# A change to a kernel

A Trainium2 kernel in raw Bass. Each change is traced through the code before it is run; then its result is given, and at the end why.

## The inputs

From the reference program:

~~~python
kernel_name = 'mk_xattn_ffn_d1_seqx_r8_259e78'
~~~

The reference program's inputs, by name, type and shape:

~~~text
x: float32 [4, 512, 128]
ctx_1024: float32 [4, 32, 128]
L0_xattn_Wq: float32 [128, 128]
L0_xattn_Wkv: float32 [128, 256]
L0_xattn_Wout: float32 [128, 128]
L0_xattn_bout: float32 [128]
L0_ffn_slot_query: float32 [1, 16, 128]
L0_ffn_d_Wq: float32 [128, 128]
L0_ffn_d_Wk: float32 [128, 128]
L0_ffn_d_Wv: float32 [128, 128]
L0_ffn_d_Wo: float32 [128, 128]
L0_ffn_d_bq: float32 [128]
L0_ffn_d_bk: float32 [128]
L0_ffn_d_bv: float32 [128]
L0_ffn_d_bo: float32 [128]
L0_ffn_c_Wq: float32 [128, 128]
L0_ffn_c_Wk: float32 [128, 128]
L0_ffn_c_Wv: float32 [128, 128]
L0_ffn_c_Wo: float32 [128, 128]
L0_ffn_c_bq: float32 [128]
L0_ffn_c_bk: float32 [128]
L0_ffn_c_bv: float32 [128]
L0_ffn_c_bo: float32 [128]
L0_ffn_e_ln_g: float32 [16, 128]
L0_ffn_e_ln_b: float32 [16, 128]
L0_ffn_e_W1: float32 [16, 128, 512]
L0_ffn_e_b1: float32 [16, 512]
L0_ffn_e_Wg: float32 [16, 128, 512]
L0_ffn_e_bg: float32 [16, 512]
L0_ffn_e_W2: float32 [16, 512, 128]
L0_ffn_e_b2: float32 [16, 128]
~~~

## The kernel

This version passes the check below. Parts that the changes do not touch are left out, as marked.

~~~python
from contextlib import ExitStack
import concourse.bass as bass
from concourse import mybir
F32 = mybir.dt.float32
BF16 = mybir.dt.bfloat16
ALU = mybir.AluOpType
ACT = mybir.ActivationFunctionType
AX = mybir.AxisListType
P = 128
B = 4
T = 512
NT = T // P
D = 128
H = 16
DH = D // H
MEM = 32
KEYS = MEM + T
S = 16
F = 512
FC = F // P
EPS = 1e-5
SCALE = DH ** -0.5
BIG = -1.0e30
HG = 4
NGB = H // HG
NGROUPS = B * NGB
LEAD = 2
TICKS = 14
UNITS = 12
Q_TERMS = [0, 0, 1, 1, 2, 0]
K_TERMS = [0, 1, 0, 1, 0, 2]
SHIFT_ROW = 2 * DH * len(Q_TERMS)
SLOTS = NGROUPS + 2
A_STATS, A_RSTD, A_NORM, A_T, A_Q, A_K, A_V, A_VLAST = 0, 2, 4, 8, 10, 14, 28, 30
A_END = A_VLAST + 3
SLOT_QUERY_SLOT, SLOT_QUERY_TICK = 1, 7
FOLD_SLOT, FOLD_TICK = 4, 9
MAX_TICK, SHIFT_TICK = 1, 4
PV_TICKS = (2, 5, 8, 11, 12)
P_TOK, P_ATT, P_OUT, P_STATS, P_RSTD, P_NORM, P_T = (2, 5, 8, 11), 14, 17, 18, 20, 22, 26
P_SD, P_VD, P_QC, P_PT, P_PV, P_SUM = (29, 33), 37, 39, (41, 44), (46, 49), 52
P_END = P_SUM + 2
READ = 1
KEY_TILES = [(P * j, max(0, P * j - MEM)) for j in range(NT)] + [(KEYS - P, T - MEM)]
KT = len(KEY_TILES)
COLS = [T - q for _, q in KEY_TILES]
AT = [0, 0, 0, COLS[2], COLS[2] + COLS[3]]
SCORE_UNITS = [(3, (0,)), (0, (0, 1)), (2, (0,)), (1, (0,)), (3, (1,)), (1, (1,)), (2, (1,)),
               (3, (2,)), (1, (2,)), (0, (2, 3)), (2, (2,)), (3, (3,)), (1, (3,)), (2, (3,))]
def projection_step(slot, tick):
    slot, tick = slot + tick // TICKS, tick % TICKS
    b, step = (slot + 1) // NGB + 1, (slot + 1) % NGB * TICKS + tick
    if slot < -1 or b >= B or (b == 1 and step < A_K):
        return None, -1
    return b, step
def finish_step(slot, tick):
    slot, tick = slot + tick // TICKS, tick % TICKS
    at = slot - NGB - 1
    return (at // NGB, at % NGB * TICKS + tick) if at >= 0 and at // NGB < B - 1 else (None, -1)
PROJ_USES = {A_T: "xnT", A_Q: "q", A_K: "k", A_V: "v", A_VLAST: "vlast"}
# ... lines 61 to 79 left out
def finish_uses(b, n):
    for at, what in ((P_TOK, "tok"), (P_PT, "pT"), (P_PV, "pv"), (P_SD, "sd")):
        if n in at:
            return [(b, what, at.index(n))]
    one = {P_ATT: "att", P_OUT: "out", P_T: "xn2T", P_QC: "qc", P_VD: "vd", P_SUM: "sum"}
    return [(b, one[n])] if n in one else []
AREA0, AREA1 = count_uses()
CAUSAL_MADE = 6
CONSTS_MADE = CAUSAL_MADE + 7 + P // S
FILL = {P_ATT: 5, P_OUT: 2, P_STATS: 3, P_T: 16}
POOL_PAIRS = 2 * B - 2
def program(nc, i, out):
    with ExitStack() as ctx:
        def sb(name, shape, dt=F32):
            return ctx.enter_context(nc.sbuf_tensor(name, shape, dt))
        def ps(name, shape, dt=F32):
            return ctx.enter_context(nc.psum_tensor(name, shape, dt))
        def sem(name):
            return ctx.enter_context(nc.semaphore(name))
        score_bank = [ps(f"score_bank{n}", [P, 512]) for n in range(3)]
        scoreT_bank = [ps(f"scoreT_bank{n}", [P, 512]) for n in range(2)]
# ... lines 101 to 143 left out
        qp = sb("qp", [P, 3, T], BF16)
        kp = sb("kp", [P, 3, KEYS], BF16)
        kmem = sb("kmem", [P, 3, B * MEM], BF16)
        res = sb("res", [P, T])
        resk = sb("resk", [P, T])
        q_stack = [sb(f"q_stack{n}", [P, H // 2, T], BF16) for n in range(2)]
        k_stack = [sb(f"k_stack{n}", [P, H, KEYS], BF16) for n in range(2)]
# ... lines 151 to 155 left out
        probs = [sb(f"probs{n}", [P, UNITS, 512]) for n in range(2)]
# ... lines 157 to 228 left out
         max_chain, scoreT_ready, exp_done, diag_done, pv_done, oT_copied, shift_row, slotq_done, qd_done,
         x_plus, stats2_done, rstd2_done, vare2_done, norm2_done, rden_done, sd_chain, sd_exp, od_done, sum_copied,
         o_chain, o_pool, hT_copied, hT_zeroed, oh_ready, kzero_done, x_b, tile_stats, tile_stats2, v_zero, q_zeroed, sd_recip, att_done, attT_done, x_added, xn2T_done, qc_done, kdT_done, vd_done, pdT_done, ad_done, c_summing, cols_done, up_ready, silu_in, silu_done, uv_done, uvT_ready, uvT_copied, y_ready, y_copied,
         yT_ready, o2_done, kcT_ready, kcT_copied, kheads_done, vheads_done, vo_ready, vo_copied, c_scored, c_reduced,
         c_shifted, c_exped, c_summed, c_normed, c_transposed, c_copied, c_mixed, mix_copied, last_y_done, y_done) = (s[n] for n in names)
        out_sent = [sem(f"out_sent{n}") for n in range(2)]
        stack_init = sem("stack_init")
        q_stacked = [sem(f"q_stacked{b}") for b in range(B)]
        k_stacked = [sem(f"k_stacked{b}") for b in range(B)]
        shift_in = [sem(f"shift_in{n}") for n in range(2)]
        NQ_DMA = [16 * (len(Q_TERMS) + (b >= 2)) for b in range(B)]
        ROWS_DMA = 16 * 6
        LATE_DMA = 16 * 12
        NK_DMA = 16 * (2 * len(K_TERMS))
        def wait_area(eng, sem_drained, n):
            if n:
                eng.wait_ge(sem_drained, n)
        def unit_of_scores(group, k):
            return SCORE_UNITS[k]
        def scores_cols(tile):
            return min(MEM + P * (tile + 1), 512)
        def projection_bank(b, name):
            first = {"xnT": scoreT_bank[0], "k": score_bank[0], "v": score_bank[1], "vlast": score_bank[2]}
            return first.get(name, area0) if b == 0 else area0
        finish_banks = [area1, *score_bank, *scoreT_bank]
        bank_of, previous, last_in = {}, {}, {}
        for name, n in AREA1.items():
            k = 0 if name[0] < B - 1 else (n - AREA1[(B - 1, "tok", 0)]) % len(finish_banks)
            bank_of[name], previous[name] = finish_banks[k], last_in.get(k)
            last_in[k] = name
        def read(name):
            b, what = name[0], name[1]
            if what == "tok":
                return att_done, NT * b + name[2] + 1
            if what in ("sd", "pT", "pv"):
                return {"sd": sd_exp, "pT": pdT_done, "pv": od_done}[what], 2 * b + name[2] + 1
            return {"att": attT_done, "out": x_added, "xn2T": xn2T_done, "qc": qc_done,
                    "vd": vd_done, "sum": ad_done}[what], b + 1
        c_banks = [*score_bank, pv_bank]
        block = ctx.enter_context(nc.Block())
        @block.sync
        def _(sp):
            sp.dma_start(x[:, 0, :, :], i["x"][0].rearrange("(t p) d -> p t d", p=P)).then_inc(x_in0, 16)
            sp.dma_start(ctx_in[:, :], i["ctx_1024"].rearrange("b m d -> (b m) d")).then_inc(ctx_in_sem, 16)
            sp.dma_start(wq[:, :], i["L0_xattn_Wq"]).then_inc(attn_w_in, 16)
            sp.dma_start(wkv[:, :], i["L0_xattn_Wkv"]).then_inc(attn_w_in, 16)
            def stack_q(b, part):
                for t in range(len(Q_TERMS)):
                    if Q_TERMS[t] == part:
                        sp.dma_start(q_stack[b % 2][2 * DH * t:2 * DH * (t + 1), :, :],
                                     qp[:, part, :]).then_inc(q_stacked[b], 16)
            def stack_k(b, part):
                for t in range(len(K_TERMS)):
                    if K_TERMS[t] == part:
                        for g in range(2):
                            row = 2 * DH * t + DH * g
                            sp.dma_start(k_stack[b % 2][row:row + DH, g::2, :],
                                         kp[64 * g:64 * (g + 1), part, :]).then_inc(k_stacked[b], 16)
            def stack_sequence(b):
                if b < 2:
                    sp.wait_ge(kzero_done, 2 * (b + 1))
                    sp.wait_ge(consts, 1)
                    for g in range(2):
                        sp.dma_start(k_stack[b][SHIFT_ROW + 2 * g:SHIFT_ROW + 2 * g + 2, g::2, :],
                                     one_rows[:, :]).then_inc(stack_init, 16)
                else:
                    sp.wait_ge(scoreT_ready, UNITS * NGB * (b - 1))
                    sp.wait_ge(consts, 4)
                    sp.dma_start(q_stack[b % 2][SHIFT_ROW:SHIFT_ROW + 4, :, :], zero_rows[:, :]).then_inc(q_stacked[b], 16)
                for part, (s_q, n_q, s_k, n_k) in enumerate((
                        (q_first, b + 1, k_first, b + 1),
                        (q_second, 2 * b + 1, q_second, 2 * b + 2),
                        (q_third, 2 * b + 1, q_third, 2 * b + 2))):
                    sp.wait_ge(s_q, n_q)
                    stack_q(b, part)
                    if part == 0:
                        sp.wait_ge(mem_copied, b + 1)
                    sp.wait_ge(s_k, n_k)
                    stack_k(b, part)
            def shift_rows(group):
                sp.wait_ge(area0_drained, AREA0[("shift", group)] + 1)
                b, gl = divmod(group, NGB)
                sp.dma_start(q_stack[b % 2][SHIFT_ROW:SHIFT_ROW + 4, 2 * gl:2 * gl + 2, :],
                             shiftT[group % 2][:, :]).then_inc(shift_in[group % 2], 16)
            for b in range(1, B):
                sp.dma_start(x[:, b, :, :], i["x"][b].rearrange("(t p) d -> p t d", p=P)).then_inc(x_in1, 16)
            stack_sequence(0)
            for slot in range(-LEAD, NGROUPS):
# ... lines 317 to 345 left out
                elif slot >= 12:
                    if slot == 12:
                        sp.wait_ge(scoreT_ready, UNITS * 12)
                    for e in range(3 * (slot - 12), 3 * (slot - 12) + 3):
                        sp.dma_start(wg[e], i["L0_ffn_e_Wg"][e]).then_inc(wg_in, 16)
            sp.wait_ge(scoreT_ready, UNITS * NGROUPS)
            for e in range(12, S):
                sp.dma_start(w1[e], i["L0_ffn_e_W1"][e]).then_inc(w1_in, 16)
                sp.dma_start(wg[e], i["L0_ffn_e_Wg"][e]).then_inc(wg_in, 16)
            for dst, name in ((bg_rows, "L0_ffn_e_bg"), (b1_rows, "L0_ffn_e_b1")):
                if name == "L0_ffn_e_b1":
                    sp.wait_ge(pv_done, NGROUPS)
                    for e in range(S):
                        sp.dma_start(w2[e], i["L0_ffn_e_W2"][e].rearrange("(p c) d -> p c d", c=FC)).then_inc(w2_in, 16)
# ... lines 360 to 374 left out
        def _(pool):
            made = [0]
            def const(ins):
                made[0] += 1
                ins.then_inc(pool_const, 1)
                pool.wait_ge(pool_const, made[0])
            const(nc.gpsimd.memset(mhalf[:, :], -0.5))
            const(nc.gpsimd.memset(ident[:, :], 0.0))
            const(nc.gpsimd.affine_select(out=ident[:, :], in_=ident[:, :], compare_op=ALU.not_equal, fill=1.0,
                                          base=0, pattern=[[-1, P]], channel_multiplier=1))
            def rstd_of(n, done_stats, v, mvs, r, s_v, s_r):
                pool.wait_ge(done_stats, n + 1)
                nc.gpsimd.tensor_scalar(v, mvs, EPS, None, ALU.add).then_inc(s_v, 1)
                pool.wait_ge(s_v, n + 1)
                nc.gpsimd.tensor_tensor(r, v, mhalf[:, :], ALU.pow).then_inc(s_r, 1)
            def cut(n, parts, left, s_stacked):
                if s_stacked is not None:
                    pool.wait_ge(s_stacked[0], s_stacked[1])
                pool.wait_ge(q_second, n + 1)
                nc.gpsimd.tensor_tensor(parts[2], left, parts[1], ALU.subtract).then_inc(q_third, 1)
            def cut_q(b):
                cut(2 * b, (None, qp[:, 1, :], qp[:, 2, :]), res[:, :],
                    (q_stacked[b - 1], NQ_DMA[b - 1]) if b else None)
            def cut_k(b):
                if b:
                    copy_memory(b)
                stacked = (k_stacked[b - 1], NK_DMA) if b else None
                cut(2 * b + 1, (None, kp[:, 1, MEM:], kp[:, 2, MEM:]), resk[:, :], stacked)
            def copy_memory(b):
                pool.wait_ge(kmem_part, 4)
                if b:
                    pool.wait_ge(k_stacked[b - 1], NK_DMA)
                nc.gpsimd.tensor_copy(kp[:, :, 0:MEM], kmem[:, :, MEM * b:MEM * (b + 1)]).then_inc(mem_copied, 1)
            def diagonal(group, n):
                pr = probs[group % 2]
                pool.wait_ge(exp_done, UNITS * group + HG * (n + 1))
                for j in ((0,), (1,), (2, 3, 4))[n]:
                    first_key, first_query = KEY_TILES[j]
                    ahead = first_query - (first_key - MEM)
                    v = pr[:, HG * n:HG * (n + 1), AT[j]:AT[j] + P - ahead]
                    ins = nc.gpsimd.affine_select(out=v, in_=v, compare_op=ALU.is_ge, fill=0.0, base=ahead,
                                                  pattern=[[0, HG], [1, P - ahead]], channel_multiplier=-1)
                ins.then_inc(diag_done, 1)
            def add_row(n, b, row, normalised):
                pool.wait_ge(normalised, b + 1)
                xb = x[:, b, :, :]
                nc.gpsimd.tensor_tensor(xb, xb, row[:, :].unsqueeze(1).broadcast_to([P, NT, D]),
                                        ALU.add).then_inc(n, 1)
            zeros = k0.bitcast(mybir.dt.uint32)
            nc.gpsimd.memset(zeros[:, zeros.shape[1] // 2:], 0).then_inc(kzero_done, 1)
            rstd_of(0, stats_done, vare[:, :], mv[:, :, 1], rstd[:, :], vare_done, rstd_done)
            const(nc.gpsimd.tensor_copy(identb[:, :], ident[:, :]))
            const(nc.gpsimd.memset(causal[:, :], 0.0))
            const(nc.gpsimd.affine_select(out=causal[:, :], in_=causal[:, :], compare_op=ALU.is_ge, fill=BIG,
                                          base=0, pattern=[[-1, P]], channel_multiplier=1))
            assert made[0] == CAUSAL_MADE
            copy_memory(0)
            nc.gpsimd.memset(k1.bitcast(mybir.dt.uint32), 0).then_inc(kzero_done, 2)
            cut_q(0)
            cut_k(0)
            rstd_of(1, stats_done, vare[:, :], mv[:, :, 1], rstd[:, :], vare_done, rstd_done)
            const(nc.gpsimd.memset(head_of[:, :], 1.0))
            const(nc.gpsimd.affine_select(out=head_of[:, :], in_=head_of[:, :], compare_op=ALU.is_ge, fill=0.0,
                                          base=0, pattern=[[-DH, H]], channel_multiplier=1))
            const(nc.gpsimd.affine_select(out=head_of[:, :], in_=head_of[:, :], compare_op=ALU.is_ge, fill=0.0,
                                          base=DH - 1, pattern=[[DH, H]], channel_multiplier=-1))
            const(nc.gpsimd.memset(slot_head[:, :, :], 1.0))
            const(nc.gpsimd.affine_select(out=slot_head[:, :, :], in_=slot_head[:, :, :], compare_op=ALU.is_ge,
                                          fill=0.0, base=0, pattern=[[P, 2], [-S, H]], channel_multiplier=1))
            const(nc.gpsimd.affine_select(out=slot_head[:, :, :], in_=slot_head[:, :, :], compare_op=ALU.is_ge,
# ... lines 445 to 451 left out
            def slot_queries():
                pool.wait_ge(area0_drained, AREA0["slotq"] + 1)
                nc.gpsimd.tensor_tensor(qd_heads[:, :, :], qdT[:, :].unsqueeze(1).broadcast_to([P, H, S]),
                                    head_of[:, :].unsqueeze(2).broadcast_to([P, H, S]), ALU.mult).then_inc(slotq_done, 1)
            for slot in range(-LEAD, SLOTS):
                for tick in range(TICKS):
                    if (slot, tick) == (-1, 0):
                        pool.wait_ge(bout_in, 16)
                        add_row(x_b, 0, bout_row, norm_done)
                    if (slot, tick) == (SLOT_QUERY_SLOT, SLOT_QUERY_TICK + 2):
                        slot_queries()
                    if (slot, tick) == (NGB, 0):
                        pool.wait_ge(rows_in, ROWS_DMA)
                        nc.gpsimd.tensor_tensor(slot_rows[:, :], slot_rows[:, :], dbo_row[:, :],
                                                ALU.add).then_inc(o_pool, 1)
# ... lines 467 to 483 left out
            add_row(x_plus, B - 1, cbo_row, norm2_done)
            pool.wait_ge(o_chain, 3)
            nc.gpsimd.tensor_scalar(vare[0:B * S, 0:1], o_mv[:, 1:2], EPS, None, ALU.add).then_inc(o_pool, 1)
            pool.wait_ge(o_pool, 2)
            nc.gpsimd.tensor_tensor(rstd[0:B * S, 0:1], vare[0:B * S, 0:1], mhalf[0:B * S, 0:1],
                                    ALU.pow).then_inc(o_pool, 1)
            pool.wait_ge(kcT_copied, 2)
            for b in range(B):
                nc.gpsimd.tensor_tensor(vc_heads[:, b, :, :], vcT[:, b, :].unsqueeze(1).broadcast_to([P, H, S]),
                                        head_of[:, :].unsqueeze(2).broadcast_to([P, H, S]),
                                        ALU.mult).then_inc(vheads_done, 1)
            def add_residual(pair):
                b, half = divmod(pair, 2)
                pool.wait_ge(mix_copied, pair + 1)
                yp = y[:, pair % 2, :, :]
                nc.gpsimd.tensor_tensor(yp, yp, x[:, b, 2 * half:2 * half + 2, :], ALU.add).then_inc(y_done, 1)
            for pair in range(2 * B):
                pool.wait_ge(c_summed, pair + 1)
                if pair >= 2:
                    pool.wait_ge(c_transposed, pair - 1)
                nc.gpsimd.tensor_tensor(c_prob[pair % 2].rearrange("p (a s) -> p a s", s=S),
                                        c_exp[pair % 3].rearrange("p (a s) -> p a s", s=S),
# ... lines 506 to 512 left out
        def _(act):
# ... lines 514 to 523 left out
            def slot_queries():
                act.wait_ge(area0_filled, AREA0["slotT"] + 1)
                nc.scalar.activation(slotsT[:, :], area0[:, 0:S], ACT.Copy).then_inc(area0_drained, 1)
                act.wait_ge(area0_filled, AREA0["slotq"] + 1)
                nc.scalar.activation(qdT[:, :], area0[:, 0:S], ACT.Identity,
                                     bias=db["q"][:, 0:1]).then_inc(area0_drained, 1)
            def fold_queries():
                act.wait_ge(area0_filled, AREA0["wkT"] + 1)
                nc.scalar.activation(wkT, area0[:, 0:D], ACT.Copy).then_inc(area0_drained, 1)
                act.wait_ge(area0_filled, AREA0["fold"] + 1)
                nc.scalar.activation(key_bias[:, :], area0[:, 2 * P:2 * P + 2], ACT.Copy).then_inc(fold_copied, 1)
                nc.scalar.activation(qd_fold[:, :], area0[:, 0:2 * P], ACT.Copy).then_inc(area0_drained, 1)
            def project(b, step):
                if step == A_T + READ:
                    act.wait_ge(area0_filled, AREA0[(b, "xnT")] + 1)
                    nc.scalar.activation(xnT[:, 0:MEM], ctxT[:, b, :], ACT.Copy).then_inc(ctx_placed, 1)
                    nc.scalar.activation(xnT[:, MEM:], projection_bank(b, "xnT")[:, :], ACT.Copy).then_inc(area0_drained, 1)
                if step == A_Q + READ:
                    act.wait_ge(area0_filled, AREA0[(b, "q")] + 1)
                    if b:
                        act.wait_ge(q_stacked[b - 1], NQ_DMA[b - 1])
                    nc.scalar.activation(qp[:, 0, :], area0[:, :], ACT.Copy).then_inc(q_first, 1)
                if step == A_Q + 3:
                    act.wait_ge(res_done, 2 * b + 1)
                    nc.scalar.activation(qp[:, 1, :], res[:, :], ACT.Copy).then_inc(q_second, 1)
                if step == A_K + READ:
                    act.wait_ge(area0_filled, AREA0[(b, "k")] + 1)
                    if b:
                        act.wait_ge(k_stacked[b - 1], NK_DMA)
                    nc.scalar.activation(kp[:, 0, MEM:], projection_bank(b, "k")[:, :], ACT.Copy).then_inc(k_first, 1)
                if step == A_K + 3:
                    act.wait_ge(res_done, 2 * b + 2)
                    nc.scalar.activation(kp[:, 1, MEM:], resk[:, :], ACT.Copy).then_inc(q_second, 1)
                if step == A_V + READ:
                    act.wait_ge(area0_filled, AREA0[(b, "v")] + 1)
                    if b < 2:
                        act.wait_ge(consts, (2, 4)[b])
                    if b >= 2:
# ... lines 562 to 589 left out
                if n in P_PT:
                    act.wait_ge(area1_filled, act_waits)
                    nc.scalar.activation(pdT[:, P_PT.index(n), :], bank[:, :], ACT.Copy).then_inc(pdT_done, 1)
            def exp_unit(group, u):
                m = UNITS * group + u
                act.wait_ge(scoreT_ready, m + 1)
                if u == 0 and group >= 2:
                    act.wait_ge(pv_done, group - 1)
                cols = (COLS[0], COLS[1], AT[4] + COLS[4])[u // HG]
                nc.scalar.activation(probs[group % 2][:, u, 0:cols], scoreT_bank[m % 2][:, 0:cols], ACT.Exp,
                                     scale=SCALE).then_inc(exp_done, 1)
            def copy_oT(group):
                act.wait_ge(pv_done, group + 1)
                b, gl = divmod(group, NGB)
                if b:
                    act.wait_ge(area1_filled, AREA1[(b - 1, "tok", NT - 1)] + 1)
                nc.scalar.activation(oT[:, gl, :], pv_bank[:, :], ACT.Copy).then_inc(oT_copied, 1)
            for step in range(A_END):
                project(0, step)
# ... lines 609 to 635 left out
            def copy_uvT(g):
                act.wait_ge(uvT_ready, g + 1)
                if g >= 2:
                    act.wait_ge(y_ready, g - 1)
                nc.scalar.activation(uvT[g % 2], scoreT_bank[g % 2][:, :], ACT.Copy).then_inc(uvT_copied, 1)
            def silu(n):
                act.wait_ge(silu_in, n + 1)
                t = (ub, gb)[n % 2][n // 2 % 2]
                nc.scalar.activation(t, t, ACT.Silu).then_inc(silu_done, 1)
# ... lines 645 to 655 left out
            def c_exponentiate(pair):
                act.wait_ge(c_shifted, pair + 1)
                nc.scalar.activation(c_exp[pair % 3], c_exp[pair % 3], ACT.Exp, scale=SCALE).then_inc(c_exped, 1)
            def c_copy(pair):
                act.wait_ge(c_transposed, pair + 1)
                if pair >= 2:
                    act.wait_ge(c_mixed, pair - 1)
                nc.scalar.activation(c_probT[pair % 2], scoreT_bank[pair % 2][:, :], ACT.Copy).then_inc(c_copied, 1)
            def mix_copy(pair):
                act.wait_ge(c_mixed, pair + 1)
                if pair >= 2:
                    act.wait_ge(out_sent[pair % 2], 16 * (pair // 2))
                nc.scalar.activation(y[:, pair % 2, :, :].rearrange("p t d -> p (t d)"),
                                     (area0, area1)[pair % 2][:, 0:2 * D], ACT.Copy).then_inc(mix_copied, 1)
# ... lines 670 to 686 left out
        def _(pe):
            wv = wkv[:, D:2 * D]
            shift_bank = area0[:, :].bitcast(BF16)
            def use0(name):
                if AREA0[name]:
                    pe.wait_ge(area0_drained, AREA0[name])
            def use1(name):
                if previous[name] is not None:
                    pe.wait_ge(*read(previous[name]))
# ... lines 696 to 701 left out
            def slot_queries():
                pe.wait_ge(slot_w_in, 16 * 4)
                use0("slotT")
                nc.tensor.transpose(area0[:, 0:S], slots[:, :], ident[0:S, 0:S]).then_inc(area0_filled, 1)
                use0("slotq")
                nc.tensor.matmul(area0[:, 0:S], dw["q"][:, :], slotsT[:, :], start=True,
                                 stop=True).then_inc(area0_filled, 1)
            def fold_queries():
                pe.wait_ge(late_w_in, LATE_DMA)
                pe.wait_ge(slotq_done, 1)
                use0("wkT")
                nc.tensor.transpose(area0[:, 0:D], dw["k"][:, :], ident[:, :]).then_inc(area0_filled, 1)
                use0("fold")
                queries = qd_heads[:, :, :].rearrange("p h s -> p (h s)")
                nc.tensor.matmul(area0[:, 0:2 * P], wkT, queries, start=True, stop=True)
                for c in range(2):
                    mm = nc.tensor.matmul(area0[:, 2 * P + c:2 * P + c + 1], queries[:, P * c:P * (c + 1)],
                                          db["k"][:, 0:1], start=True, stop=True)
                mm.then_inc(area0_filled, 1)
            def project(b, step):
# ... lines 722 to 730 left out
                if step == A_Q:
                    nc.tensor.matmul(bank[:, :], wq_cols[:, :], xnT[:, MEM:], start=True, stop=True).then_inc(area0_filled, 1)
                if step == A_K:
                    nc.tensor.matmul(bank[:, :], wk_cols[:, :], xnT[:, MEM:], start=True, stop=True).then_inc(area0_filled, 1)
                if step == A_V:
                    for t in range(NT):
                        mm = nc.tensor.matmul(bank[:, P * t:P * (t + 1)], xnT[:, P * t:P * (t + 1)], wv,
                                              start=True, stop=True)
                    mm.then_inc(area0_filled, 1)
                if step == A_VLAST:
                    nc.tensor.matmul(bank[:, 0:D], xnT[:, KEYS - P:KEYS], wv, start=True, stop=True).then_inc(area0_filled, 1)
            def score_unit(group, k):
                n = TICKS * group + k
                b, gl = divmod(group, NGB)
                tile, heads = unit_of_scores(group, k)
                if k == 0 and gl == 0:
                    pe.wait_ge(q_stacked[b], NQ_DMA[b])
                    pe.wait_ge(k_stacked[b], NK_DMA)
                    if b < 2:
                        pe.wait_ge(stack_init, 32 * (b + 1))
                        pe.wait_ge(q_zeroed, b + 1)
                    if b == 0:
                        pe.wait_ge(pool_const, CAUSAL_MADE)
                        pe.wait_ge(area0_drained, AREA0[(0, "vlast")] + 1)
                if n >= 3:
                    pe.wait_ge(scores_reduced, n - 2)
                bank = score_bank[n % 3]
                q, keys = q_stack[b % 2], k_stack[b % 2]
                cols = scores_cols(tile)
                first = True
                def masked(h, t, at, lo, hi):
                    nonlocal first
                    nc.tensor.matmul(bank[:, at:at + hi - lo], q[:, h // 2, P * t:P * (t + 1)], keys[:, h, lo:hi],
                                     start=first, stop=False, skip_group_check=True)
                    first = False
                    d = MEM + P * t
                    a = max(lo, d)
                    return nc.tensor.matmul(bank[:, at + a - lo:at + hi - lo], identb[:, :], causal[:, a - d:hi - d],
                                            start=False, stop=True, skip_group_check=True)
# ... lines 770 to 775 left out
            def shift_rows(group):
                use0(("shift", group))
                pe.wait_ge(max_chain, 3 * (group + 1))
                for t in range(NT):
                    mm = nc.tensor.transpose(shift_bank[0:8, P * t:P * (t + 1)],
                                             shift[group % 2][:, t].rearrange("p g a s -> p (g a s)"), identb[:, :])
                mm.then_inc(area0_filled, 1)
            def scoreT_unit(group, u):
                m = UNITS * group + u
                b, gl = divmod(group, NGB)
                if u == 0:
                    pe.wait_ge(shift_in[group % 2], 16 * (group // 2 + 1))
                if m >= 2:
                    pe.wait_ge(exp_done, m - 1)
                bank = scoreT_bank[m % 2]
                q, keys = q_stack[b % 2], k_stack[b % 2]
                h = HG * gl + u % HG
                for j in ((0,), (1,), (2, 3, 4))[u // HG]:
                    first_key, first_query = KEY_TILES[j]
                    mm = nc.tensor.matmul(bank[:, AT[j]:AT[j] + COLS[j]], keys[:, h, first_key:first_key + P],
                                          q[:, h // 2, first_query:T], start=(AT[j] == 0), stop=True,
                                          skip_group_check=True)
                mm.then_inc(scoreT_ready, 1)
            def pv_piece(group, piece):
                b, gl = divmod(group, NGB)
                pr, v = probs[group % 2], v_aug[b % 2]
                if piece == 0:
                    pe.wait_ge(exp_done, UNITS * (group + 1))
                    if gl == 0:
                        pe.wait_ge(area0_drained, AREA0[(b, "vlast")] + 1)
# ... lines 806 to 818 left out
            def keep_clock(products):
                for _ in range(products):
                    nc.tensor.matmul(pv_bank[:, :], identb[:, :], kp[:, 0, 0:T], start=True, stop=True)
# ... lines 822 to 914 left out
            def up(g, k):
# ... lines 916 to 921 left out
                if n >= len(up_banks):
                    pe.wait_ge(silu_in, n - len(up_banks) + 1)
                for j in range(HG):
                    mm = nc.tensor.matmul(up_banks[n % len(up_banks)][32 * j:32 * j + 32, :], hT[:, HG * g + j, :],
                                          (w1, wg)[k][HG * g + j], start=True, stop=True)
                mm.then_inc(up_ready, 1)
            def turn(g):
                pe.wait_ge(uv_done, g + 1)
                if g >= 2:
                    pe.wait_ge(uvT_copied, g - 1)
                for c in range(FC):
                    mm = nc.tensor.transpose(scoreT_bank[g % 2][:, P * c:P * (c + 1)], uv[g % 2][:, c::FC], ident[:, :])
                mm.then_inc(uvT_ready, 1)
# ... lines 935 to 950 left out
            def turn_y(g):
                pe.wait_ge(y_copied, g + 1)
                if g == 0:
                    pe.wait_ge(silu_in, 5)
                nc.tensor.transpose(area1[:, P * g:P * (g + 1)], ysb[:, P * g:P * (g + 1)],
                                    ident[:, :]).then_inc(yT_ready, 1)
# ... lines 957 to 978 left out
            def c_scores(pair):
                b, half = divmod(pair, 2)
                pe.wait_ge(kheads_done, b + 1)
                if pair == 3:
                    pe.wait_ge(vo_copied, 2)
                if pair >= 4:
                    pe.wait_ge(c_shifted, pair - 3)
                for r in range(2):
                    t = 2 * half + r
                    mm = nc.tensor.matmul(c_banks[pair % 4][:, 256 * r:256 * (r + 1)], qcT[:, b, P * t:P * (t + 1)],
                                          kc_heads[:, b, :, :].rearrange("p h s -> p (h s)"), start=True, stop=True)
                mm.then_inc(c_scored, 1)
            def c_transpose(pair):
                pe.wait_ge(c_normed, pair + 1)
                if pair >= 2:
                    pe.wait_ge(c_copied, pair - 1)
                for c in range(4):
                    mm = nc.tensor.transpose(scoreT_bank[pair % 2][:, P * c:P * (c + 1)],
                                             c_prob[pair % 2][:, P * c:P * (c + 1)], ident[:, :])
                mm.then_inc(c_transposed, 1)
            def c_mix(pair):
                b, half = divmod(pair, 2)
                pe.wait_ge(c_copied, pair + 1)
                pe.wait_ge(vo_copied, 2)
                if pair >= 2:
                    pe.wait_ge(mix_copied, pair - 1)
                for r in range(2):
                    for c in range(2):
                        mm = nc.tensor.matmul((area0, area1)[pair % 2][:, D * r:D * (r + 1)],
                                              c_probT[pair % 2][:, P * (2 * r + c):P * (2 * r + c + 1)],
                                              vo[:, b, c, :], start=(c == 0), stop=(c == 1))
                mm.then_inc(c_mixed, 1)
# ... lines 1011 to 1029 left out
        def _(dve):
            U32 = mybir.dt.uint32
            zeros = k0.bitcast(U32)
            nc.vector.memset(zeros[:, 0:zeros.shape[1] // 2], 0).then_inc(kzero_done, 1)
            nc.vector.memset(one_rows[:, :], 1.0).then_inc(consts, 1)
            def norm_stats(n, src, st, m, done, per_tile):
                for t in range(NT):
                    nc.vector.bn_stats(st[:, t, :], src[:, t, :]).then_inc(per_tile, 1)
                dve.wait_ge(per_tile, NT * (n + 1))
                for t in range(NT):
                    ins = nc.vector.bn_aggr(m[:, t, :], st[:, t, :])
                ins.then_inc(done, 1)
            def normalise(n, src, dst, m, r, s_r, done):
                dve.wait_ge(s_r, n + 1)
                for t in range(NT):
                    ins = nc.vector.tensor_scalar(dst[:, t, :], src[:, t, :], m[:, t, 0:1], r[:, t:t + 1],
                                                  ALU.subtract, ALU.mult)
                ins.then_inc(done, 1)
            def values_ones(n):
                nc.vector.memset(v_aug[n][:, NT, :, :], 0.0).then_inc(v_zero, 1)
                dve.wait_ge(v_zero, n + 1)
                nc.vector.memset(v_aug[n][P - MEM:P, NT, :, DH:DH + 1], 1.0)
                nc.vector.memset(v_aug[n][:, 0:NT, :, DH:DH + 1], 1.0).then_inc(consts, 1)
            def project(b, step):
                if step == A_STATS:
                    dve.wait_ge(x_in0 if b == 0 else x_in1, 16 if b == 0 else 16 * (B - 1))
                    norm_stats(b, x[:, b, :, :], stats, mv, stats_done, tile_stats)
                if step == A_NORM:
# ... lines 1058 to 1060 left out
                if step == A_Q + 2:
                    dve.wait_ge(q_first, b + 1)
                    if b:
                        dve.wait_ge(q_third, 2 * b - 1)
                    nc.vector.tensor_tensor(res[:, :], area0[:, :], qp[:, 0, :], ALU.subtract).then_inc(res_done, 1)
                    dve.wait_ge(res_done, 2 * b + 1)
                    dve.sem_inc(area0_drained, 1)
                if step == A_K + 2:
                    dve.wait_ge(k_first, b + 1)
                    if b:
                        dve.wait_ge(q_third, 2 * b)
                    nc.vector.tensor_tensor(resk[:, :], projection_bank(b, "k")[:, :], kp[:, 0, MEM:], ALU.subtract).then_inc(res_done, 1)
                    dve.wait_ge(res_done, 2 * b + 2)
                    dve.sem_inc(area0_drained, 1)
# ... lines 1075 to 1083 left out
            def reduce_unit(group, k):
# ... lines 1085 to 1089 left out
                if tile == 0:
                    nc.vector.tensor_reduce(m[:, 0, :, heads[0] // 2], bank[:, 0:2 * cols].rearrange("p (a n) -> p a n", a=2),
                                            AX.X, ALU.max)
                    nc.vector.tensor_reduce(tailmax[group % 2][:, :, heads[0] // 2],
                                            bank[:, 2 * cols:2 * cols + 2 * MEM].rearrange("p (a n) -> p a n", a=2),
                                            AX.X, ALU.max).then_inc(scores_reduced, 1)
                else:
                    h = heads[0]
                    nc.vector.tensor_reduce(m[:, tile, h % 2, h // 2:h // 2 + 1], bank[:, 0:cols], AX.X,
                                            ALU.max).then_inc(scores_reduced, 1)
            def shift_of(group):
                m, sh = rowmax[group % 2], shift[group % 2]
                dve.wait_ge(scores_reduced, TICKS * (group + 1))
                if group >= 2:
                    dve.wait_ge(area0_filled, AREA0[("shift", group - 2)] + 1)
# ... lines 1105 to 1110 left out
                lo = sh[:, :, :, 1, :].rearrange("p t g s -> p (t g) s")
                nc.vector.tensor_scalar(hi, mm, -1.0, None, ALU.mult).then_inc(max_chain, 1)
                dve.wait_ge(max_chain, 3 * group + 2)
                nc.vector.scalar_tensor_tensor(out=lo, in0=mm, scalar=-1.0, in1=hi, op0=ALU.mult,
                                               op1=ALU.subtract).then_inc(max_chain, 1)
            def shift_copy(group):
                dve.wait_ge(area0_filled, AREA0[("shift", group)] + 1)
                if group >= 2:
                    dve.wait_ge(shift_in[group % 2], 16 * (group // 2))
                nc.vector.tensor_copy(shiftT[group % 2][:, :], area0[:, :].bitcast(BF16)[0:8, 0:T])\
                    .then_inc(area0_drained, 1)
# ... lines 1122 to 1227 left out
            def add_bias(g, k):
                n = 2 * g + k
                if n == 0:
                    dve.wait_ge(b1_in, 16 * 2 * HG)
                dve.wait_ge(up_ready, n + 1)
                nc.vector.tensor_tensor((ub, gb)[k][g % 2], up_banks[n % len(up_banks)][:, :], (b1_rows, bg_rows)[k][:, g, :],
                                        ALU.add).then_inc(silu_in, 1)
            def times(g):
                dve.wait_ge(silu_done, 2 * g + 2)
                if g >= 2:
                    dve.wait_ge(uvT_ready, g - 1)
                nc.vector.tensor_tensor(uv[g % 2], ub[g % 2], gb[g % 2], ALU.mult).then_inc(uv_done, 1)
# ... lines 1240 to 1255 left out
            def key_heads(b):
                nc.vector.tensor_tensor(kc_heads[:, b, :, :], kcT[:, b, :].unsqueeze(1).broadcast_to([P, H, S]),
                                        head_of[:, :].unsqueeze(2).broadcast_to([P, H, S]),
                                        ALU.mult).then_inc(kheads_done, 1)
            def c_shift(pair):
                bank = c_banks[pair % 4][:, :].rearrange("p (a s) -> p a s", s=S)
                m = c_max[pair % 2]
                dve.wait_ge(c_scored, pair + 1)
                nc.vector.tensor_reduce(m[:, :], bank, AX.X, ALU.max).then_inc(c_reduced, 1)
                dve.wait_ge(c_reduced, pair + 1)
                if pair >= 3:
                    dve.wait_ge(c_normed, pair - 2)
                nc.vector.tensor_tensor(c_exp[pair % 3].rearrange("p (a s) -> p a s", s=S), bank,
                                        m[:, :].unsqueeze(2).broadcast_to([P, 2 * H, S]),
                                        ALU.subtract).then_inc(c_shifted, 1)
            def c_sums(pair):
                dve.wait_ge(c_exped, pair + 1)
                if pair >= 2:
                    dve.wait_ge(c_normed, pair - 1)
                nc.vector.tensor_reduce(c_sum[pair % 2][:, :], c_exp[pair % 3].rearrange("p (a s) -> p a s", s=S),
                                        AX.X, ALU.add).then_inc(c_summing, 1)
                dve.wait_ge(c_summing, pair + 1)
                nc.vector.reciprocal(c_sum[pair % 2][:, :], c_sum[pair % 2][:, :]).then_inc(c_summed, 1)
            def c_result(pair):
                b, half = divmod(pair, 2)
                dve.wait_ge(c_mixed, pair + 1)
                dve.wait_ge(x_plus, b + 1)
                dve.wait_ge(out_sent[pair % 2], 16 * (pair // 2))
                nc.vector.tensor_tensor(y[:, pair % 2, :, :].rearrange("p t d -> p (t d)"),
                                        (area0, area1)[pair % 2][:, 0:2 * D],
                                        x[:, b, 2 * half:2 * half + 2, :].rearrange("p t d -> p (t d)"),
                                        ALU.add).then_inc(last_y_done, 1)
# ... lines 1288 to 1298 left out
INS = ["x", "ctx_1024", "L0_xattn_Wq", "L0_xattn_Wkv", "L0_xattn_Wout", "L0_xattn_bout", "L0_ffn_slot_query",
# ... lines 1300 to 1303 left out
def kernel(**inputs):
# ... lines 1305 to 1309 left out
    for name in INS:
        a = np.ascontiguousarray(inputs[name])
        arrays[f"in_{name}"] = a
        args[name] = nc.dram_tensor(f"in_{name}", a.shape, mybir.dt.from_np(a.dtype), kind="ExternalInput").ap()
    out = nc.dram_tensor("out", (B, T, D), F32, kind="ExternalOutput").ap()
# ... lines 1315 to 1318 left out
~~~

## The check

Each version is built for the chip and then run in the instruction-level simulator with its race detector on. The run must end, and the outputs must be finite and agree with the reference within bounds. A version can fail by a data race, a semaphore race, a deadlock, NaN or inf, wrong values, a read of memory that it has not written, or a refusal by the build. The simulator fills memory that was never written with NaN and refuses most reads of bytes that still belong to an earlier tile.

## Change 1, to the kernel above

~~~diff
--- before.py
+++ after.py
@@ -250,6 +250,12 @@
         def projection_bank(b, name):
             first = {"xnT": scoreT_bank[0], "k": score_bank[0], "v": score_bank[1], "vlast": score_bank[2]}
             return first.get(name, area0) if b == 0 else area0
+        def probs_bank(m):
+            k = m - UNITS * (NGROUPS - 2)
+            if k < 0:
+                return scoreT_bank[m % 2], 2
+            ring = [*scoreT_bank, *score_bank]
+            return ring[k % len(ring)], 2 if k < 2 else None if k < len(ring) else len(ring)
         finish_banks = [area1, *score_bank, *scoreT_bank]
         bank_of, previous, last_in = {}, {}, {}
         for name, n in AREA1.items():
@@ -266,6 +272,13 @@
                     "vd": vd_done, "sum": ad_done}[what], b + 1
         c_banks = [*score_bank, pv_bank]
         block = ctx.enter_context(nc.Block())
+        def stack_k(eng, b, part):
+            for t in range(len(K_TERMS)):
+                if K_TERMS[t] == part:
+                    for g in range(2):
+                        row = 2 * DH * t + DH * g
+                        eng.dma_start(k_stack[b % 2][row:row + DH, g::2, :],
+                                     kp[64 * g:64 * (g + 1), part, :]).then_inc(k_stacked[b], 16)
         @block.sync
         def _(sp):
             sp.dma_start(x[:, 0, :, :], i["x"][0].rearrange("(t p) d -> p t d", p=P)).then_inc(x_in0, 16)
@@ -277,13 +290,6 @@
                     if Q_TERMS[t] == part:
                         sp.dma_start(q_stack[b % 2][2 * DH * t:2 * DH * (t + 1), :, :],
                                      qp[:, part, :]).then_inc(q_stacked[b], 16)
-            def stack_k(b, part):
-                for t in range(len(K_TERMS)):
-                    if K_TERMS[t] == part:
-                        for g in range(2):
-                            row = 2 * DH * t + DH * g
-                            sp.dma_start(k_stack[b % 2][row:row + DH, g::2, :],
-                                         kp[64 * g:64 * (g + 1), part, :]).then_inc(k_stacked[b], 16)
             def stack_sequence(b):
                 if b < 2:
                     sp.wait_ge(kzero_done, 2 * (b + 1))
@@ -304,7 +310,8 @@
                     if part == 0:
                         sp.wait_ge(mem_copied, b + 1)
                     sp.wait_ge(s_k, n_k)
-                    stack_k(b, part)
+                    if (b, part) != (0, 1):
+                        stack_k(sp, b, part)
             def shift_rows(group):
                 sp.wait_ge(area0_drained, AREA0[("shift", group)] + 1)
                 b, gl = divmod(group, NGB)
@@ -432,6 +439,8 @@
             nc.gpsimd.memset(k1.bitcast(mybir.dt.uint32), 0).then_inc(kzero_done, 2)
             cut_q(0)
             cut_k(0)
+            pool.wait_ge(q_second, 2)
+            stack_k(pool, 0, 1)
             rstd_of(1, stats_done, vare[:, :], mv[:, :, 1], rstd[:, :], vare_done, rstd_done)
             const(nc.gpsimd.memset(head_of[:, :], 1.0))
             const(nc.gpsimd.affine_select(out=head_of[:, :], in_=head_of[:, :], compare_op=ALU.is_ge, fill=0.0,
@@ -596,7 +605,7 @@
                 if u == 0 and group >= 2:
                     act.wait_ge(pv_done, group - 1)
                 cols = (COLS[0], COLS[1], AT[4] + COLS[4])[u // HG]
-                nc.scalar.activation(probs[group % 2][:, u, 0:cols], scoreT_bank[m % 2][:, 0:cols], ACT.Exp,
+                nc.scalar.activation(probs[group % 2][:, u, 0:cols], probs_bank(m)[0][:, 0:cols], ACT.Exp,
                                      scale=SCALE).then_inc(exp_done, 1)
             def copy_oT(group):
                 act.wait_ge(pv_done, group + 1)
@@ -785,9 +794,11 @@
                 b, gl = divmod(group, NGB)
                 if u == 0:
                     pe.wait_ge(shift_in[group % 2], 16 * (group // 2 + 1))
-                if m >= 2:
-                    pe.wait_ge(exp_done, m - 1)
-                bank = scoreT_bank[m % 2]
+                bank, back = probs_bank(m)
+                if back is None:
+                    pe.wait_ge(scores_reduced, TICKS * NGROUPS)
+                elif m >= back:
+                    pe.wait_ge(exp_done, m - back + 1)
                 q, keys = q_stack[b % 2], k_stack[b % 2]
                 h = HG * gl + u % HG
                 for j in ((0,), (1,), (2, 3, 4))[u // HG]:
~~~

### Trace

1. The hunks, in the diff's order.
- `probs_bank(m)` is new: for the last two groups (m from 168) it gives a ring of five PSUM banks, `scoreT_bank[0..1]` then `score_bank[0..2]`, and a distance.
- `stack_k` moves out of the sync block and takes `eng`. It touches `kp`, `k_stack[b % 2]` and `k_stacked[b]`.
- SP's `stack_sequence` skips `(b, part) == (0, 1)`.
- Pool gets `pool.wait_ge(q_second, 2)` and `stack_k(pool, 0, 1)` after `cut_k(0)`.
- ACT's `exp_unit` reads `probs_bank(m)[0]`.
- PE's `scoreT_unit` writes that bank, and waits on `scores_reduced` or `exp_done`.

2. Ring indices. UNITS * (NGROUPS - 2) = 12 * 14 = 168.
- m = 167: k = -1, `scoreT_bank[1]`, back 2, as before.
- m = 168: k = 0, `scoreT_bank[0]`, back 2, so PE waits `exp_done` >= 167. Unit 166, the last on that bank, is the 167th exp.
- m = 170, 171, 172: `score_bank[0..2]`, back None, wait `scores_reduced` >= 14 * 16 = 224.
- m = 173: k = 5, `scoreT_bank[0]`, back 5, wait `exp_done` >= 169, which covers unit 168.
- m = 191: k = 23, ring[3] = `score_bank[1]`, wait 187, which covers unit 186 (k = 18, ring[3]).

The conditional expression parses as 2 if k < 2, else None if k < 5, else 5. ACT and PE call the same function, so they agree on the bank. ACT still waits `scoreT_ready` >= m + 1. WAR and RAW on the ring close.

3. Does the 224 wait cover every earlier reader of the score banks? There are 224 score units, one `scores_reduced` increment each. For tile 0 the increment is on the second of two reduces; the VectorE queue is strict FIFO and the next op does not start until the pipe empties, so both are over. The matmuls of those units precede their reduces. The early uses of these banks by `project(0, ...)` come before the scores. Closed.

4. Can the 224 wait hang? LEAD = 2 and loops from slot -2 place the scores of group 15 in slot 13 and the transposed scores of group 14 in slot 14. The exact tick placement is in lines left out. `shift_of(15)` itself waits for 14 * 16 = 224, and its rows must reach `shift_in` before group 15's `scoreT_unit`, so those reduces precede it anyway. Nothing printed makes a reduce of group 15 wait for `scoreT_unit(14, 2)`: PE's score units wait only for `scores_reduced` n - 2 and the stacks. No cycle appears.

5. PSUM flags and written columns in the new banks. `start=(AT[j] == 0)` is true for j = 0, 1, 2, so the first matmul of every unit clears the whole bank's bits. For u = 8 to 11, j = 3 and 4 then overwrite at columns AT[3] and AT[4]. The exp reads to AT[4] + COLS[4], exactly the extent written. Each bank is 512 fp32, so stale causal scores are not added in.

6. Later users of the score banks. `finish_banks` gives batch 3's "tok" tiles 1 to 3 to `score_bank[0..2]` with no previous user, so `use1` does not wait. Could PE overwrite a bank ACT is still exponentiating? `pv_piece(15, 0)` has PE wait `exp_done` >= 192. The batch's tok step needs group 15's `oT`, which is copied after `pv_done` 16, which follows that wait. The body of `finish` is left out, but PE queue order after the last `pv_piece` suffices if it comes later. No fault shows.

7. Semaphore sums for the moved DMAs. K_TERMS = [0, 1, 0, 1, 0, 2]; part 1 is t = 1 and 3, two halves each, so four DMAs and 64 counts. SP gives the other eight, 128. The total is 192 = NK_DMA = 16 * 12. The printed waiters of `k_stacked[0]` (PE, ACT for b = 1, Pool for b = 1) all ask for 192, the full total. No partial count is used, so the two issuing queues cannot satisfy a wait early.

8. Destination of the Pool DMAs. `k_stack[0]` rows 16 to 31 and 48 to 63, all heads, were zeroed by a DVE memset of the first half and a Pool memset of the second. SP waits `kzero_done` >= 2; Pool does not. Is the zeroing ordered?
- DVE half: Pool waits `q_second` 2; ACT's second increment follows `res_done` >= 2, from a DVE instruction long after the memset in the same FIFO.
- Pool half: later `const(...)` calls wait `pool_const` up to 6. An instruction completes only when all eight cores have done their share, and each core is FIFO, so the earlier memset has landed.

Both close. The rows for other parts are disjoint from these.

9. Source of the Pool DMAs: `kp[64 * g:64 * (g + 1), part, :]` with part 1 reads all KEYS = 544 columns. There are two writers.
- Columns 32 to 543: ACT's `kp[:, 1, MEM:]`, with `.then_inc(q_second, 1)`, the second increment. `pool.wait_ge(q_second, 2)` covers it.
- Columns 0 to 31: Pool's `copy_memory(0)`, `tensor_copy(kp[:, :, 0:MEM], ...)`, with `.then_inc(mem_copied, 1)`.

SP's old path had `sp.wait_ge(mem_copied, b + 1)` at part 0, before all its K DMAs. The Pool path has no such wait.

10. Does another wait give that order? After `copy_memory(0)`, Pool runs the k1 memset (increment only), `cut_q(0)` (wait `q_second` 1), `cut_k(0)` (b = 0, no copy, `s_stacked` None, wait `q_second` 2), the new `q_second` 2 wait, then the DMAs. The last `pool_const` wait was for 6, before the copy. `q_second` 2 comes from ACT's A_K + 3, which waits `res_done` 2; that comes from DVE after `k_first` 1, and ACT's `k_first` waits only `area0_filled` for b = 0. None of the printed links waits on `mem_copied` or on a Pool instruction after the copy.

11. Does Pool program order serve instead? The Trainium skill, on the GPSIMD engine, says consecutive Pool instructions are not a barrier between the Q7 cores: completion gates what waits on the semaphore, and other cores may still be writing. The DMAs' descriptors come from a pair of cores and their data is read by SDMA engines over all 128 partitions, while cores 2 to 7 own partitions 32 to 127. To the detector, the copy into `kp[:, 1, 0:MEM]` and the DMA's read of those bytes are likely unordered. The `cut_k(0)` subtract in between raises `q_third`, but Pool does not wait for it. The suspicion holds: a RAW through SBUF with no wait.

12. Remaining places. Reuse of `kp` part 1 by batch 1 is guarded: ACT waits `k_stacked[0]` >= 192 at A_K + READ before A_K + 3, and Pool waits the same in `copy_memory(1)`. The DMAs have no cast and no transpose, so SWDGE is legal, and their shapes match the former SP ones.

13. Weighing: the bank ring holds by its counts. The moved stack lost the `mem_copied` wait, and its four DMAs read the memory columns with nothing ordering them after Pool's copy. In time the copy probably finishes well before, so the values would likely be right, but a race detector goes by order. The forecast is a data race on `kp` between `copy_memory(0)` and Pool's `stack_k`. The doubt left is whether the detector counts Pool issue order as enough for a Pool-issued DMA.

Verdict before the run: it fails with a data race (chance of passing: 30 in 100).

### Result

The version failed with a data race.

~~~text
RaceCondition: Single-core race (core 0)
READ(kp) without proper synchronization with prior op WRITE(kp) which is Pool instruction #15, but this READ is only synchronized with Pool instructions through #14. The current op is SDMA packets on SWDGE queue 0 (qPoolDynamic) engines 0,1,2,3,4,5,6,7 (#0 on engine 0).
Prior Instruction I-326 :  PL TensorCopy wait:S[kmem_part]>=4 out=[dt.bfloat16@kp_set:[[1632, 128], [544, 3], [1, 32]]] in=[dt.bfloat16@kmem_set:[[384, 128], [128, 3], [1, 32]]]  update:S[mem_copied]++1
Current Instruction I-333 :  PL DMACopy wait:S[q_second]>=2 out=[dt.bfloat16@k_stack0_set+139264:[[8704, 8], [1088, 8], [1, 544]]] in=[dt.bfloat16@kp_set+544:[[1632, 64], [1, 1], [1, 544]]] queue=qPoolDynamic mode=Copy oob_is_err=True cce_op=AluOpType.bypass single_packet=False ant_dge_precooked=False  update:S[k_stacked0]+=16
~~~

## Trying a fix

Steps 9 to 11 found it: I-333's READ(kp) is the first part-1 DMA of `stack_k(pool, 0, 1)`, ordered only through Pool instruction #14, while I-326, #15, is `copy_memory(0)`. The repair must supply SP's lost wait, `mem_copied` >= 1, before Pool issues these DMAs.

~~~diff
--- before.py
+++ after.py
@@ -441,4 +441,5 @@
             cut_k(0)
             pool.wait_ge(q_second, 2)
+            pool.wait_ge(mem_copied, 1)
             stack_k(pool, 0, 1)
             rstd_of(1, stats_done, vare[:, :], mv[:, :, 1], rstd[:, :], vare_done, rstd_done)
~~~

`copy_memory(0)` raises `mem_copied` once its write has landed, so all four DMAs follow it; the copy precedes the wait in Pool's stream, so no cycle arises. The next `mem_copied` increment, from `copy_memory(1)`, comes later on Pool and cannot race. The `k_stacked[0]` total stays 192. What remains is a fault the race may have hidden: the destination zeroing, or the ring of score banks, whose neighbours partly lie in left-out lines. Chance of passing: 85 in 100.

The patched version stopped with an error in the simulator.

~~~text
RuntimeError: Attempt to update semaphore #212 k_stacked0 in software dma but it must start at 0 and instead its value is 64
~~~

### A second try, on top of the first

The first race no longer shows: the run went on to a fault that stopped it elsewhere, a software DMA's update of `k_stacked0`, which must start at 0 but stood at 64. `stack_k` raises `k_stacked[b]` from either engine. SP's part 0 alone has six DMAs, 96 counts, and four had arrived. The change's `stack_k(pool, 0, 1)` put a software DMA on a semaphore already in use; the Trainium skill's DMA page asks for a dedicated one at 0 at first use. A repair needs a new semaphore for Pool's 64 counts, leaving SP 128, and every printed wait on `k_stacked[0]` must follow: PE's `score_unit`, ACT's A_K + READ and Pool's `copy_memory`. `cut_k(1)` calls `copy_memory(1)` first, so needs no second wait.

~~~diff
--- before.py
+++ after.py
@@ -241,4 +241,10 @@
         LATE_DMA = 16 * 12
         NK_DMA = 16 * (2 * len(K_TERMS))
+        k_pooled = sem("k_pooled")
+        NK_POOL = 16 * (2 * K_TERMS.count(1))
+        def wait_k_stacked(eng, b):
+            eng.wait_ge(k_stacked[b], NK_DMA if b else NK_DMA - NK_POOL)
+            if b == 0:
+                eng.wait_ge(k_pooled, NK_POOL)
         def wait_area(eng, sem_drained, n):
             if n:
@@ -279,5 +285,6 @@
                         row = 2 * DH * t + DH * g
                         eng.dma_start(k_stack[b % 2][row:row + DH, g::2, :],
-                                     kp[64 * g:64 * (g + 1), part, :]).then_inc(k_stacked[b], 16)
+                                     kp[64 * g:64 * (g + 1), part, :]).then_inc(
+                                         k_pooled if (b, part) == (0, 1) else k_stacked[b], 16)
         @block.sync
         def _(sp):
@@ -406,10 +413,10 @@
                 if b:
                     copy_memory(b)
-                stacked = (k_stacked[b - 1], NK_DMA) if b else None
+                stacked = (k_stacked[b - 1], NK_DMA) if b > 1 else None
                 cut(2 * b + 1, (None, kp[:, 1, MEM:], kp[:, 2, MEM:]), resk[:, :], stacked)
             def copy_memory(b):
                 pool.wait_ge(kmem_part, 4)
                 if b:
-                    pool.wait_ge(k_stacked[b - 1], NK_DMA)
+                    wait_k_stacked(pool, b - 1)
                 nc.gpsimd.tensor_copy(kp[:, :, 0:MEM], kmem[:, :, MEM * b:MEM * (b + 1)]).then_inc(mem_copied, 1)
             def diagonal(group, n):
@@ -560,5 +567,5 @@
                     act.wait_ge(area0_filled, AREA0[(b, "k")] + 1)
                     if b:
-                        act.wait_ge(k_stacked[b - 1], NK_DMA)
+                        wait_k_stacked(act, b - 1)
                     nc.scalar.activation(kp[:, 0, MEM:], projection_bank(b, "k")[:, :], ACT.Copy).then_inc(k_first, 1)
                 if step == A_K + 3:
@@ -756,5 +763,5 @@
                 if k == 0 and gl == 0:
                     pe.wait_ge(q_stacked[b], NQ_DMA[b])
-                    pe.wait_ge(k_stacked[b], NK_DMA)
+                    wait_k_stacked(pe, b)
                     if b < 2:
                         pe.wait_ge(stack_init, 32 * (b + 1))
~~~

`k_pooled` is 0 when Pool's first DMA uses it and ends at 4 * 16 = 64; SP's eight DMAs bring `k_stacked[0]` to 128. Each printed consumer waits for both totals, so the stack and the reuse of `kp` stay ordered. A left-out wait for 192 on `k_stacked[0]` would hang, and one more semaphore must fit. The ring of score banks has still not been run to the end; its counts look sound. Chance of passing: 80 in 100.

The patched version passed the check.

The patched version passes the check; it was not run on a chip. It cures both faults: the `mem_copied` wait orders the read, and `k_pooled` starts unused. Nothing of the change is given up; Pool only waits for its copy. The second try's "four had arrived" is not shown: the message gives a value, and a DMA's 16 can arrive in parts. No left-out wait for 192 on `k_stacked[0]` stopped this run.

## Why change 1 failed

Two rules decide the case. On the Trainium skill's GPSIMD page, completion gates only what waits on an instruction's semaphore, and to the detector Pool issue order does not order the copy before the DMA. Before the change, SP's `sp.wait_ge(mem_copied, b + 1)` at part 0 protected these lines.

The DMA page asks for one dedicated semaphore, at 0 at first DMA use. Before the change only SP's DMAs raised `k_stacked[0]`; the moved `stack_k` made Pool's software DMAs join it after SP had started counting.

To the detector, the memset and two subtracts issued in between do not order the copy before the DMA's read of `kp`.

The trace in hindsight. The forecast of a data race was right; steps 9 to 11 decided it. The trace missed the second fault. Step 7's sum holds, but a right total does not make the semaphore fit to share, and step 12's "so SWDGE is legal" looked at cast, transpose and shapes, not at the semaphore's start.

Step 3 says "the next op does not start until the pipe empties"; the VectorE page adds that an op not held starts earlier. Step 4 says score units "wait only for `scores_reduced` n - 2 and the stacks"; only the first unit of a batch waits for the stacks, and in batch 0 it also waits on `pool_const` and `area0_drained`. Group 15 has none of these waits. Its `shift_of(15)` argument covers group 15's `scoreT_unit`, while the new 224 wait stands in group 14 (m = 170 to 172), so it does not bear on that wait.

Steps 4 and 6 lean on left-out placement and `count_uses`. The patched version keeps the bank ring as the change wrote it and ran to its end, so the check shows no hang or race there. Step 13's doubt is settled: Pool issue order does not count. Step 8's closure of the Pool half holds in the check too: the first report has the read synchronized with Pool instructions through #14, and the memset comes before `copy_memory(0)`, #15.

To carry over. When a DMA is moved to another issuing engine, list every wait the old queue had passed before it, and find for each writer of the source range, and for each earlier use of the destination, a wait on the new queue that orders it, directly or through other waits. A Pool copy issued earlier on that same queue still needs such a wait or an explicit drain. Then check the DMA's own semaphore: a software DMA needs one that is 0 at its first use, and every consumer has to be ordered after the new total as well, directly or through other waits.
